# A change to a kernel

A Trainium2 kernel in raw Bass. Each change is traced through the code before it is run; then its result is given, and at the end why.

## The inputs

From the reference program:

~~~python
kernel_name = 'mk_adaln_d1_jaxref_r4_f7cf9a'
~~~

The reference program's inputs, by name, type and shape:

~~~text
L0_attn_x: float32 [4, 1024, 512]
L0_attn_ln1_g: float32 [512]
L0_attn_ln1_b: float32 [512]
L0_attn_ln2_g: float32 [512]
L0_attn_ln2_b: float32 [512]
L0_attn_tm_w: float32 [512]
L0_attn_tm_u: float32 [512]
L0_attn_tm_mu_r: float32 [512]
L0_attn_tm_mu_k: float32 [512]
L0_attn_tm_mu_v: float32 [512]
L0_attn_tm_Wr: float32 [512, 512]
L0_attn_tm_Wk: float32 [512, 512]
L0_attn_tm_Wv: float32 [512, 512]
L0_attn_tm_Wout: float32 [512, 512]
L0_attn_cm_mu_r: float32 [512]
L0_attn_cm_mu_k: float32 [512]
L0_attn_cm_Wr: float32 [512, 512]
L0_attn_cm_Wk: float32 [512, 512]
L0_attn_cm_Wv: float32 [512, 512]
L0_ffn_Wr: float32 [8, 512]
L0_ffn_Wg: float32 [8, 352, 512]
L0_ffn_Wu: float32 [8, 352, 512]
L0_ffn_Wd: float32 [8, 512, 352]
L0_ffn_Wsg: float32 [704, 512]
L0_ffn_Wsu: float32 [704, 512]
L0_ffn_Wsd: float32 [512, 704]
L0_c: float32 [4, 512]
L0_wmod: float32 [512, 3072]
~~~

## The kernel

This version passes the check below. Parts that the changes do not touch are left out, as marked.

~~~python
import math
from contextlib import ExitStack
import concourse.bass as bass
from concourse import mybir
ALU = mybir.AluOpType
ACT = mybir.ActivationFunctionType
AX = mybir.AxisListType
F32 = mybir.dt.float32
F32R = mybir.dt.float32r
I32 = mybir.dt.int32
P = 128
D = 512
# ... lines 13 to 15 left out
NT = N // P
TPB = T // P
EPS = 1e-5
E = 8
# ... lines 20 to 23 left out
R = 2 * P
# ... lines 25 to 27 left out
NJ = NPAIR + NSINGLE
FU = 15
SPLIT = 19
LAG = 4
STEPS = 2 * FU + LAG
# ... lines 33 to 37 left out
GROUPS = [(0, 8), (8, 8), (16, 8), (24, 4), (28, 4)]
GT = max(size for _, size in GROUPS)
assert all(n0 + size == n1 for (n0, size), (n1, _) in zip(GROUPS, GROUPS[1:] + [(NT, 0)]))
# ... lines 41 to 47 left out
    def done(self, n, name):
        return self.sem, n * len(self.at) + self.at[name]
# ... lines 50 to 52 left out
    def done(self, n, name):
        return self.sem_of[name], n + 1
class Tile:
    def __init__(self, pair, offset, count, first=0):
        self.pair, self.offset, self.count, self.first = pair, offset, count, first
        self.p = offset % 2
        self.n = offset if pair is None else 2 * pair + offset
        self.half = offset // 2 if pair is None else pair + offset // 2
    def back(self, d):
        return Tile(self.pair, self.offset - d, self.count, self.first)
    def real(self):
        return self.pair is not None or self.first <= self.offset < self.count
    def pairs_since(self, first):
        return Tile(self.pair, self.offset - first, NT // 2)
    def only(self, n):
        return self.pair is None and self.n == n
# ... lines 69 to 74 left out
assert sum(is_single(j) for j in range(NJ)) == NSINGLE and not is_single(NJ - 1)
EARLY0 = 2 * FU
ROUTED0 = 2 * SPLIT
LATE0 = ROUTED0 + NU
UNITS = 2 * NT + NU
class Unit:
    def __init__(self, u):
        self.u = u
        self.slot = u % 2
        self.routed = ROUTED0 <= u < LATE0
        self.early, self.late = u < ROUTED0, u >= LATE0
        if self.routed:
            k = u - ROUTED0
# ... lines 88 to 101 left out
    def first_late(self):
        return self.late and self.n == SPLIT
def slot_of(n):
    return (n - FU) % 2 if n < SPLIT else n % 2
def loads_of(n):
    if n < SPLIT:
        return (n - FU) // 2 + 1
    return len([m for m in range(FU, SPLIT) if slot_of(m) == slot_of(n)]) + (n - SPLIT) // 2 + 1
UNIT = {u: Unit(u) for u in range(EARLY0, UNITS)}
def units_of(j):
    if j < 0:
        return [ROUTED0 + j]
    if j < NJ:
        return [u for u in range(ROUTED0, LATE0) if UNIT[u].load == j]
# ... lines 116 to 118 left out
def split_places():
    hi_first, hi_middle, lo_before, lo_after = ({u: [] for u in UNIT} for _ in range(4))
    hi_first[ROUTED0 - 1].append((0, "gu"))
    lo_before[ROUTED0 - 1].append((0, "gu"))
    for j in range(NJ + 2):
# ... lines 124 to 131 left out
        elif alone:
# ... lines 133 to 144 left out
assert pieces_in_turn(HI_FIRST, HI_MIDDLE) == pieces_in_turn(LO_BEFORE, LO_AFTER)
# ... lines 146 to 148 left out
assert combined_at(NT // 2 - 1)[0] < NT
# ... lines 150 to 167 left out
    done = -lead
# ... lines 169 to 172 left out
        done = max(done, CHANNEL_UP_TO[n])
    for s in range(done, STEPS + 1):
        channel_step(Tile(None, s, NT))
def in_fused(v):
    return v.real() and v.n < 2 * FU
def group_of(n):
    return next(g for g, (n0, size) in enumerate(GROUPS) if n0 <= n < n0 + size)
def group_at(step, wait):
    for g, (n0, size) in enumerate(GROUPS):
# ... lines 182 to 187 left out
assert SCATTERED == list(range(24))
# ... lines 189 to 196 left out
def build(nc, io, out):
# ... lines 198 to 210 left out
    with ctx:
# ... lines 212 to 217 left out
        def flat(ap):
            return ap.rearrange("p a b -> p (a b)")
# ... lines 220 to 227 left out
        row_of_tile = tables.put("row_of_tile", [P, NJ], I32)
# ... lines 229 to 233 left out
        assert tables.at <= consts.at
# ... lines 235 to 240 left out
        shift = {name: after_vecs.put("shift_" + name, [P, 1, E]) for name in ("pair", "single")}
        single_from = after_vecs.put("single_from", [P, 1, E])
        assert after_vecs.at <= consts.at
# ... lines 244 to 293 left out
        assert first.at <= nc.sbuf_usable_end
        mod_rows = [ring[0:B, p, :] for ring in (h_t, hh, hin_t) for p in range(2)]
        gate_sign, gate_neg = xh[0:B, :], flat(diff1[0:B, :, :])
        second = Shelf(nc, w1_at)
# ... lines 298 to 316 left out
        second.at = max(second.at, w1_at + 8 * 4 * C * D + 4 * (2 * D + D + 8 * D))
# ... lines 318 to 338 left out
        assert second.at <= route_at
        routing = Shelf(nc, route_at)
        slots = routing.put("slots", [P, 2, NT], I32)
        w1 = routing.put("w1", [P, NT, 1])
        w2 = routing.put("w2", [P, NT, 1])
        route = {name: routing.put("route_" + name, [P, GT, E]) for name in ("iota", "ex", "sc", "oh1", "oh2")}
        slot_f = Shelf(nc, routing.at - 2 * 4 * GT * E).put("slot_f", [P, 2 * NT, 1])
        out_slots = Shelf(nc, routing.at - 4 * GT * E).put("out_slots", [P, 2, NT], I32)
        assert GT * E == 2 * NT
# ... lines 348 to 351 left out
        region = routing.put("region", [P, 1, E])
# ... lines 353 to 355 left out
        assert routing.at <= kept_at
# ... lines 357 to 361 left out
        assert made.at <= sc_at + 4 * 2 * D
# ... lines 363 to 372 left out
        assert third.at <= w1_at
# ... lines 374 to 376 left out
        assert fourth.at <= route_at
        temp = Shelf(nc, w2_at + 4 * RAW)
        count = {name: temp.put("count_" + name, [P, 1, E]) for name in ("total", "padded", "even", "paired", "single", "pair_end", "single_end")}
# ... lines 380 to 388 left out
        row_f = temp.put("row_f", [P, NJ, 1])
        assert temp.at <= w2_at + 4 * (2 * RAW - D)
# ... lines 391 to 474 left out
        tk_pe = steps("tk_pe", "turned", "cv")
# ... lines 476 to 492 left out
        pads_zero = sem("pads_zero")
        dn_pad = sem("dn_pad")
        raw_pad = sem("raw_pad")
        hid_pad = sem("hid_pad")
        route_vec = sem("route_vec")
        route_exp = sem("route_exp")
        route_pe = sem("route_pe")
        route_done = sem("route_done")
# ... lines 501 to 527 left out
            return [ap[:, c, :] for c in range(n)]
        def turn(pe, bank, rows):
            for c in range(C):
                last = pe.transpose(bank[:, c * P:(c + 1) * P], rows[:, c * P:(c + 1) * P], ident[:])
            return last
        def bank_chunks(bank):
            return bank[:].rearrange("p (c t) -> p c t", c=C)
        PS_R, PS_K, PS_T1, PS_O, PS_TR = psum[0:5]
        PS_V = psum[5:7]
        PS_R2, PS_T23, PS_K2, PS_TK = psum[0], psum[2], psum[4], psum[6]
        PS_CV = PS_K2
        PS_LG = psum[3][:, F:F + 16]
        PS_RANK = psum[3][:, F + 16:F + 16 + (GT + 1) * E].rearrange("p (t e) -> p t e", e=E)
        def mod_t_ready(t):
            batch = t.n // TPB
            return mod_t_in[batch % 2], 16 * (batch // 2) + 16
        def wait_h_rows(eng):
            for p in range(2):
                eng.wait_ge(h_out[p], 16 * (NT // 2))
        MOD_AT = [1, 2, 7, 8, 9, 14]
        MOD_DONE = MOD_AT[-1]
# ... lines 549 to 554 stand in the diff
        def load_raw_gu(sp, i, gu_rows):
            sp.dma_start(raw[i][:, 0:C * GU], gu_rows).then_inc(raw_gu_in[i], 16)
        def load_raw_dn(sp, i, dn_rows):
            whole = FK - 1
            sp.dma_start(raw[i][:, C * GU:C * GU + whole * D].rearrange("p (k d) -> p k d", k=whole),
                         dn_rows[0:whole * P, :].rearrange("(k p) d -> p k d", p=P)).then_inc(raw_dn_in[i], 16)
            sp.dma_start(raw[i][0:F - whole * P, C * GU + whole * D:RAW],
                         dn_rows[whole * P:F, :]).then_inc(raw_dn_in[i], 16)
        def wait_a2(eng):
            eng.wait_ge(*lg_vec.done(NT - 1, "copied"))
            for p in range(2):
                eng.wait_ge(xres_out[p], 16 * (NT // 2))
                eng.wait_ge(h3_out[p], 16 * (NT // 2))
        def wait_routed(eng):
            for p in range(2):
                eng.wait_ge(ys_out[p], 16 * len(range(p, NU, 2)))
        PS_X, PS_G, PS_U, PS_H, PS_RT, PS_Y = psum[0], psum[1:3], psum[3:5], psum[5], psum[6], psum[7]
        block = ctx.enter_context(nc.Block())
        @block.sync
        def _(sp):
            names = ["ln1_g", "ln1_b", "ln2_g", "ln2_b", "mu_r", "mu_k", "mu_v", "mu_r2", "mu_k2"]
# ... lines 576 to 600 left out
            for b in range(B):
                sp.dma_start(flat(mod1[:, b]), mod_d[b, 0:2 * D].partition_broadcast(P)).then_inc(mod1_in, 16)
# ... lines 603 to 615 left out
            def load_x(t):
                if t.pair is None and t.n < 3:
                    return
                row = sp.snap(t.n * P) if t.pair is not None else t.n * P
# ... lines 620 to 622 left out
            def store_h(t):
                row = sp.snap(t.n * P) if t.pair is not None else t.n * P
# ... lines 625 to 631 left out
            def load_hin(t):
                row = sp.snap(t.n * P) if t.pair is not None else t.n * P
# ... lines 634 to 637 left out
            def store_x2(t):
                row = sp.snap(t.n * P) if t.pair is not None else t.n * P
                sp.wait_ge(*x2_vec.done(t.n, "x2"))
                sp.dma_start(x2_d[bass.ds(row, P), :], hin_t[:, t.p, :]).then_inc(x2_out[t.p], 16)
            def load_x2(t):
                row = sp.snap(t.n * P) if t.pair is not None else t.n * P
# ... lines 644 to 655 left out
            def load_shared_gu(i):
                sp.dma_start(flat(gu_in[i][:]), io["sh_gu"][i]).then_inc(sw_in[i], 16)
# ... lines 658 to 665 left out
            def load_shared(t):
                if t.pair is None and t.n == 0:
                    for i in range(2):
                        load_shared_gu(i)
                if t.pair is None and t.n == 1:
# ... lines 671 to 674 left out
                if t.pair is None and t.n == 2 * TPB + LAG + 1:
                    sp.wait_ge(*base_vec.done(TPB - 1, "gated"))
                    load_gb(1)
            def later_x2(t):
                if t.pair is not None or t.n >= 2:
# ... lines 680 to 715 left out
            def store_rs(v):
                if not 0 < v.n < 2 * FU or v.p:
# ... lines 718 to 720 left out
                sp.wait_ge(*base_vec.done(tile, "base"))
                sp.dma_start(xres_d[row:row + P, :], rs_t[:]).then_inc(rs_out, 16)
            def load_scattered(n):
                if n == 0:
                    sp.wait_ge(route_ones, 2)
                    sp.wait_ge(route_const, 4)
                if n >= 2:
                    sp.wait_ge(sc_out[n % 2], 32 * (n // 2))
                sp.wait_ge(h3_out[n % 2], 16 * (n // 2) + 16)
                sp.dma_start(sc_rows[:, n % 2, :], h3_d[n * P:(n + 1) * P, :]).then_inc(sc_in[n % 2], 16)
            def load_next_scattered(t):
                for n in scattered_at(t.n + 1):
                    load_scattered(n)
            lead, _, channel_step = in_turn((load_mod, 0), (load_x2r, 0), (load_xr, 0), (load_shared, 0), (load_rs, LAG),
                                            (store_xres, 1), (store_h3, 1), (later_x2, -4), (store_rs, LAG))
            def channel_step_and_rows(t):
                if t.only(0):
                    sp.wait_ge(*rkv_pe.done(NT - 1, "v"))
                    sp.wait_ge(zero_out, 16 * (SPARE // P))
                channel_step(t)
                load_next_scattered(t)
# ... lines 742 to 753 stand in the diff
                order = n - FU
                if order >= 2:
                    sp.wait_ge(sr_in[order % 2], 16 * (order // 2))
                sp.dma_start(base[:, n, :], xres_d[n * P:(n + 1) * P, :]).then_inc(sr_in[order % 2], 16)
            expert_of = {}
            def load_gu(j):
                if j >= 2:
                    sp.wait_ge(*rw_lo_vec.done(j - 2, "gu_lo"))
                if j >= NJ:
                    load_raw_gu(sp, j % 2, io["sh_gu"][j - NJ])
                    return
                column = table_column(j)
                expert_of[j] = sp.value_load(eid[0:1, column:column + 1], min_val=0, max_val=E - 1)
                load_raw_gu(sp, j % 2, io["ex_gu"][bass.ds(expert_of[j], 1)].rearrange("a p c -> (a p) c"))
            def load_dn(j):
                if j >= 2:
                    sp.wait_ge(*rw_lo_vec.done(j - 2, "dn_lo"))
                if j >= NJ:
                    load_raw_dn(sp, j % 2, io["sh_dn"][j - NJ])
                else:
                    load_raw_dn(sp, j % 2, io["ex_dn"][bass.ds(expert_of[j], 1)].rearrange("a f d -> (a f) d"))
# ... lines 775 to 795 stand in the diff
                j, half = UNIT[ROUTED0 + k].load, UNIT[ROUTED0 + k].half
                column = table_column(j)
                first = sp.value_load(row_of_tile[0:1, column:column + 1], min_val=0,
                                      max_val=XS_ROWS - (P if is_single(j) else R))
                if k >= 2:
                    sp.wait_ge(*x_pe.done(k - 2, "turned"))
                sp.dma_start(ex_x[:, k % 2, :], xs_d[bass.ds(first + half * P, P), :]).then_inc(ex_in[k % 2], 16)
            sp.wait_ge(h3T_out, 16 * NT)
            sp.wait_ge(pad_out, 16 * E)
            for p in range(2):
                sp.wait_ge(sc_out[p], 32 * 13)
            sp.wait_ge(sc_last_out, 32 * (NT - 26))
            for k in range(3):
                load_rows(k)
            sp.wait_ge(rs_out, 16 * FU)
            def load_base(n):
                if n >= 2:
                    sp.wait_ge(fb_in[n % 2], 16 * (n // 2))
                sp.dma_start(base[:, n, :], xres_d[n * P:(n + 1) * P, :]).then_inc(fb_in[n % 2], 16)
            def routed_step(unit):
                if unit.k + 3 < NU:
                    load_rows(unit.k + 3)
                if unit.begins and unit.load < FU:
                    load_base(unit.load)
                elif unit.begins and SPLIT <= unit.load < NT:
                    load_residual(unit.load)
# ... lines 822 to 826 left out
            for u in range(ROUTED0, LATE0):
# ... lines 828 to 839 left out
        def _(pool):
# ... lines 841 to 894 left out
            def scatter(n):
                pool.wait_ge(route_vec, (group_of(n) + 1) * ROUTE_OPS)
                pool.wait_ge(sc_in[n % 2], 16 * (n // 2) + 16)
                for k in range(2):
                    pool.indirect_dma_start(xs_d, bass.IndirectOffsetOnAxis(ap=slots[:, k, n:n + 1], axis=0),
# ... lines 900 to 903 left out
            def route_consts(t):
# ... lines 905 to 912 left out
                pool.tensor_copy(region[:, 0, :], region_i[:]).then_inc(route_const, 1)
# ... lines 914 to 927 left out
            pool.memset(y_rows[:, 0, :], 0.0).then_inc(pads_zero, 1)
# ... lines 929 to 934 left out
            def scatter_last(n):
                pool.wait_ge(route_vec, (group_of(n) + 1) * ROUTE_OPS)
                pool.wait_ge(sc_last_in[n // 30], 64 if n < 30 else 32)
                for k in range(2):
                    pool.indirect_dma_start(xs_d, bass.IndirectOffsetOnAxis(ap=slots[:, k, n:n + 1], axis=0),
# ... lines 940 to 947 left out
            for pair in range(NT // 2):
                for k, (rows, arrived) in enumerate(((cb_y1, y1_in), (cb_y2, y2_in))):
                    if pair >= 2:
                        pool.wait_ge(*(cb_vec.done(pair - 2, "both") if k else cb_act.done(pair - 2, "first")))
                    for a in range(2):
                        n = 2 * pair + a
                        pool.indirect_dma_start(rows[:, pair % 2, a, :], None, ys_d,
                                                bass.IndirectOffsetOnAxis(ap=out_slots[:, k, n:n + 1], axis=0)
                                                ).then_inc(arrived[pair % 2], 16)
        @block.scalar
        def _(act):
            act.wait_ge(c_in, 16)
            act.activation(cT[:], cT[:], ACT.Silu).then_inc(silu_c, 1)
            for i, w in enumerate(ORDER):
# ... lines 962 to 964 left out
                act.activation(flat(hi[w][:]), staged[i], ACT.Copy).then_inc(wsplit_hi, 1)
# ... lines 966 to 989 left out
            def rwhi(t):
# ... lines 991 to 993 left out
                act.activation(flat(rw_hi[:]), PS_TR[:], ACT.Copy).then_inc(rw_act.sem, 1)
# ... lines 995 to 1015 left out
            def k2_of(t):
                if t.back(1).real():
                    act.wait_ge(*tk_pe.done(t.back(1).n, "turned"))
# ... lines 1019 to 1022 left out
            def k2hi(t):
                if t.back(1).real():
                    act.wait_ge(*tk_pe.done(t.back(1).n, "cv"))
                act.wait_ge(*tk_pe.done(t.n, "turned"))
                act.activation(flat(k2_hi[:]), PS_TK[:], ACT.Copy).then_inc(tk_act.sem, 1)
            def h3hi(t):
# ... lines 1029 to 1032 left out
                act.activation(flat(h3_hl[:, 0]), PS_T23[:], ACT.Copy).then_inc(t3_act.sem, 1)
# ... lines 1034 to 1038 left out
            def shared_hi(t):
                if t.pair is None and 1 <= t.n <= 2:
                    i = t.n - 1
                    act.wait_ge(sw_in[i], 16)
                    act.activation(flat(gu_hi[i][:]), flat(gu_in[i][:]), ACT.Copy).then_inc(sh_split_hi, 1)
                if t.pair is None and 3 <= t.n <= 4:
# ... lines 1045 to 1047 left out
                    act.activation(flat(dn_hi[i][:]), flat(dn_in[i][:]), ACT.Copy).then_inc(sh_split_hi, 1)
            def hidhi(u, follows=True):
# ... lines 1050 to 1052 left out
                act.activation(flat(hid_hi[:]), PS_H[:, 0:FK * P], ACT.Copy).then_inc(u_act.sem, 1)
# ... lines 1054 to 1065 left out
            def first_turned(t):
                if t.pair is None and t.n == LAG - 1:
# ... lines 1068 to 1072 left out
            def silu_of(v):
# ... lines 1074 to 1078 left out
                if v.n == 2 * FU - 1:
                    load_turned(FU + 1)
                else:
                    fused_turned(v.half + 1)
                if v.n == 2 * FU - 3:
                    act.wait_ge(*xh2_vec.done(NT - 1, "xhat"))
                    load_turned(FU)
# ... lines 1086 to 1090 left out
            def route_exp_of(g):
                if g is not None:
                    ex = route["ex"][:, 0:GROUPS[g][1], :]
                    act.wait_ge(route_vec, g * ROUTE_OPS + ROUTE_LESS_MAX)
                    act.activation(ex, ex, ACT.Exp).then_inc(route_exp, 1)
# ... lines 1096 to 1104 left out
            def routed_x_hi(k):
                if k >= 2:
                    act.wait_ge(*u_pe.done(ROUTED0 + k - 2, "up"))
                else:
                    act.wait_ge(*u_pe.done(max(u for u in UNIT if UNIT[u].early and UNIT[u].x_slot == k), "up"))
                act.wait_ge(*x_pe.done(k, "turned"))
                act.activation(flat(ex_x_hi[k % 2]), PS_X[:], ACT.Copy).then_inc(x_act.sem, 1)
            def expert_hi(j, part):
                if part == "gu":
                    act.wait_ge(*u_pe.done(LAST_OF[j - 2], "up"))
                    act.wait_ge(raw_gu_in[j % 2], 16 * (j // 2) + 16)
                    act.activation(flat(gu_hi[j % 2][:]), raw[j % 2][:, 0:C * GU], ACT.Copy).then_inc(rw_hi_act.sem, 1)
                else:
                    act.wait_ge(*u_pe.done(LAST_OF[j - 2], "down"))
                    act.wait_ge(raw_dn_in[j % 2], 32 * (j // 2) + 32)
                    act.activation(flat(dn_hi[j % 2][:]), raw[j % 2][:, C * GU:RAW], ACT.Copy).then_inc(rw_hi_act.sem, 1)
            def store_y(k):
                j, half = UNIT[ROUTED0 + k].load, UNIT[ROUTED0 + k].half
                column = table_column(j)
                first = NPAIR * R + (column - NPAIR) * P if is_single(j) else column * R + half * P
                act.wait_ge(*y_row_vec.done(k, "y"))
                act.dma_start(ys_d[first:first + P, :], y_rows[:, k % 2, :]).then_inc(ys_out[k % 2], 16)
# ... lines 1127 to 1138 stand in the diff
                unit = UNIT[u]
                for piece in HI_FIRST[u]:
                    expert_hi(*piece)
                if unit.k + 1 < NU:
                    routed_x_hi(unit.k + 1)
                hidhi(u - 1)
                for piece in HI_MIDDLE[u]:
                    expert_hi(*piece)
                silu(u, unit.slot)
                if unit.k >= NU - 2:
                    load_turned(SPLIT + unit.k - (NU - 2))
                if unit.k >= 2:
                    store_y(unit.k - 2)
            def first_product(q):
                p = q % 2
                if q >= 2 and q - 2 < COMBINED_FIRST:
                    act.wait_ge(final_out[p], 16 * (q // 2))
                elif q >= 2:
                    act.wait_ge(*cb_vec.done(q - 2, "out"))
                else:
                    act.wait_ge(*rw_lo_vec.done(NJ + 1, "dn_lo"))
# ... lines 1160 to 1180 left out
        def _(dve):
            def split_lo(i):
                w = ORDER[i]
                dve.wait_ge(wsplit_hi, i + 1)
                dve.tensor_tensor(flat(lo[w][:]), staged[i], flat(hi[w][:]).bitcast(F32),
# ... lines 1186 to 1215 left out
            def split_staged(t):
                if t.pair is None and t.n == 0:
# ... lines 1218 to 1220 left out
            def split_last(t):
                if t.pair is None and t.n == 0:
# ... lines 1223 to 1241 left out
            def h_of(t):
# ... lines 1243 to 1245 left out
                elif t.n == 0:
# ... lines 1247 to 1294 left out
            def rwlo(t):
                dve.wait_ge(*rw_act.done(t.n, "rw_hi"))
                dve.tensor_tensor(flat(rw_lo[:]), PS_TR[:], flat(rw_hi[:]).bitcast(F32),
# ... lines 1298 to 1339 left out
            def k2lo(t):
                dve.wait_ge(*tk_act.done(t.n, "k2_hi"))
                dve.tensor_tensor(flat(k2_lo[:]), PS_TK[:], flat(k2_hi[:]).bitcast(F32),
                                  ALU.subtract).then_inc(tk_vec.sem, 1)
            def y_of(t):
                dve.wait_ge(*tk_pe.done(t.n, "cv"))
# ... lines 1346 to 1378 left out
            def h3lo(t):
                dve.wait_ge(*t3_act.done(t.n, "h3_hi"))
                dve.tensor_tensor(flat(h3_hl[:, 1]), PS_T23[:], flat(h3_hl[:, 0]).bitcast(F32),
# ... lines 1382 to 1388 left out
            def pads(t):
                if t.pair is None and t.n == 0:
# ... lines 1391 to 1393 left out
                if t.pair is None and t.n == 2:
# ... lines 1395 to 1398 left out
            def shared_lo(t):
                if t.pair is None and 2 <= t.n <= 3:
                    i = t.n - 2
                    dve.wait_ge(sh_split_hi, i + 1)
                    dve.tensor_tensor(flat(gu_lo[i][:]), flat(gu_in[i][:]), flat(gu_hi[i][:]).bitcast(F32),
                                      ALU.subtract).then_inc(sh_split_lo, 1)
                if t.pair is None and 4 <= t.n <= 5:
                    i = t.n - 4
                    dve.wait_ge(sh_split_hi, i + 3)
                    dve.tensor_tensor(flat(dn_lo[i][:]), flat(dn_in[i][:]), flat(dn_hi[i][:]).bitcast(F32),
# ... lines 1409 to 1412 left out
            def hidlo_rows(u):
                dve.wait_ge(*u_act.done(u, "hid_hi"))
                dve.tensor_tensor(flat(hid_lo[:]), PS_H[:, 0:FK * P], flat(hid_hi[:]).bitcast(F32),
# ... lines 1416 to 1436 left out
            taken = [0]
            def link(instruction):
                taken[0] += 1
                instruction.then_inc(route_vec, 1)
                dve.wait_ge(route_vec, taken[0])
            def less_max(g):
                n0, size = GROUPS[g]
                mx, ex = row["mx"][:, 0:size, :], route["ex"][:, 0:size, :]
                dve.wait_ge(*lg_vec.done(n0 + size - 1, "copied"))
                link(dve.tensor_reduce(mx[:, :, 0], logits[:, n0:n0 + size, :], AX.X, ALU.max))
                link(dve.tensor_tensor(ex, logits[:, n0:n0 + size, :], mx.to_broadcast([P, size, E]), ALU.subtract))
                assert taken[0] == g * ROUTE_OPS + ROUTE_LESS_MAX
            def best(size, w, one_hot):
                scores, tmp, iota = route["sc"][:, 0:size, :], route["ex"][:, 0:size, :], route["iota"][:, 0:size, :]
# ... lines 1451 to 1456 left out
            def softmax_and_first(g):
                n0, size = GROUPS[g]
                ex, total, rec = route["ex"][:, 0:size, :], row["sum"][:, 0:size, :], row["rec"][:, 0:size, :]
                dve.wait_ge(route_exp, g + 1)
                link(dve.tensor_reduce(total[:, :, 0], ex, AX.X, ALU.add))
                link(dve.reciprocal(rec, total))
                link(dve.tensor_tensor(route["sc"][:, 0:size, :], ex, rec.to_broadcast([P, size, E]), ALU.mult))
                dve.wait_ge(route_const, 4)
                best(size, w1[:, n0:n0 + size, :], route["oh1"][:, 0:size, :])
            def second(g):
                n0, size = GROUPS[g]
                scores, oh1, oh2 = (flat(route[name][:, 0:size, :]) for name in ("sc", "oh1", "oh2"))
                link(dve.scalar_tensor_tensor(scores, oh1, -2.0, scores, ALU.mult, ALU.add))
                best(size, w2[:, n0:n0 + size, :], route["oh2"][:, 0:size, :])
                link(dve.tensor_tensor(flat(hot[:, GT - size:GT, :]), oh1, oh2, ALU.add))
                assert taken[0] == g * ROUTE_OPS + ROUTE_HOT
            def row_slots(g):
                n0, size = GROUPS[g]
                pos, tmp, sums = route["sc"][:, 0:size, :], route["ex"][:, 0:size, :], row["s1"][:, 0:size, :]
# ... lines 1476 to 1478 left out
                assert taken[0] == g * ROUTE_OPS + ROUTE_RANK
                for k, name in enumerate(("oh1", "oh2")):
                    link(dve.tensor_tensor(tmp, route[name][:, 0:size, :], pos, ALU.mult))
                    link(dve.tensor_reduce(sums[:, :, 0], tmp, AX.X, ALU.add))
                    link(dve.tensor_copy(slots[:, k, n0:n0 + size], sums[:, :, 0]))
                assert taken[0] == (g + 1) * ROUTE_OPS
# ... lines 1485 to 1494 left out
            def one_step(t):
                if t.only(-1):
                    wait_h_rows(dve)
                    dve.wait_ge(const_ready, CONSTS + 1)
                for stage_of, lag in ((logits_out, 3), (routing(3, row_slots), None), (routing(0, less_max), None),
                                      (first_col_2, -1), (x3, 1), (gated, 1), (xres, 1), (mixes_2, -1), (fused_hidlo, LAG), (mix_lo_2, -1),
                                      (stats_3, 1), (moments_3, 1), (fused_hid, LAG), (k2lo, 0), (h3lo, 2),
                                      (routing(1, softmax_and_first), None), (routing(2, second), None),
                                      (scaled_3, 1), (h3_of, 1), (stats_2, -3), (moments_2, -3), (xhat_2, -2),
                                      (fused_base, LAG), (pads, 0), (shared_lo, 0), (hot_pad, 0), (y_of, 0)):
                    s = t if lag is None else t.back(lag)
                    if lag is None or s.real():
                        stage_of(s)
            joined(3, time_lag, time_step, one_step)
            for i in range(2):
                dve.memset(raw[i][F % P:P, RAW - D:RAW], 0.0).then_inc(raw_pad, 1)
            def running(values, out):
                link(dve.tensor_tensor(summed[:], upto[:], values[:].to_broadcast([P, E, E]), ALU.mult))
                link(dve.tensor_reduce(out[:, 0, :], summed[:], AX.X, ALU.add))
            def expert_tables():
                total, padded, even, paired = (count[name] for name in ("total", "padded", "even", "paired"))
                pair_end = count["pair_end"]
                iota = route["iota"][:, 0:1, :]
                link(dve.tensor_tensor(upto[:], iota.to_broadcast([P, E, E]),
# ... lines 1519 to 1524 stand in the diff
                link(dve.tensor_scalar(even_i[:], count_i[:], -R, None, ALU.bitwise_and))
                link(dve.tensor_copy(even[:, 0, :], even_i[:]))
                running(even, pair_end)
                link(dve.tensor_scalar(pair_end[:], pair_end[:], float(NPAIR * R), None, ALU.min))
# ... lines 1529 to 1535 stand in the diff
                running(single, single_end)
                link(dve.tensor_scalar(step_single[:], padded[:], -1.0, float(REGION), ALU.mult, ALU.add))
                link(dve.tensor_tensor(step_single[:, :, 0:E - 1], step_single[:, :, 0:E - 1], paired[:, :, 1:E], ALU.add))
                link(dve.tensor_scalar(step_single[:, :, E - 1:E], step_single[:, :, E - 1:E], float(SPARE_PAIRS * R), None,
                                       ALU.add))
                dve.wait_ge(table_const, 1)
                for ends, steps_of, p0, p1 in ((pair_end, step_pair, 0, NPAIR), (single_end, step_single, NPAIR, NJ)):
                    here = [P, p1 - p0, E]
# ... lines 1544 to 1549 stand in the diff
                link(dve.tensor_reduce(row_f[:, :, 0], steps_below[:], AX.X, ALU.add))
# ... lines 1551 to 1556 stand in the diff
                link(dve.tensor_tensor(single_from[:], region[:], paired[:], ALU.add))
                link(dve.tensor_scalar(begin_single[:], begin_single[:], float(NPAIR * R), None, ALU.add))
                link(dve.tensor_tensor(begin_single[:], begin_single[:], pair_end[:], ALU.subtract))
                link(dve.tensor_tensor(begin_pair[:, :, 1:E], single_end[:, :, 0:E - 1], padded[:, :, 0:E - 1], ALU.subtract))
# ... lines 1561 to 1581 stand in the diff
            def hid_of(u):
                dve.wait_ge(*u_pe.done(u - 2, "turned"))
                hid_rows(u, UNIT[u].slot, UNIT[u].slot)
            def base_of(n):
                if n == FU:
                    dve.wait_ge(mod3_in, 16 * B)
                dve.wait_ge(*u_pe.done(2 * n + 1 + (0 if n < SPLIT else NU), "down"))
                dve.wait_ge(*base_vec.done(n - 1, "base"))
                dve.tensor_tensor(gated_t[:], PS_Y[:], mod3[:, n // TPB, :], ALU.mult).then_inc(base_vec.sem, 1)
                order = n - FU
                dve.wait_ge(sr_in[order % 2], 16 * (order // 2) + 16)
                if n >= 2 * COMBINED_FIRST:
                    dve.wait_ge(*cb_vec.done(n // 2, "out"))
                dve.wait_ge(*base_vec.done(n, "gated"))
                dve.tensor_tensor(base[:, n, :], base[:, n, :], gated_t[:], ALU.add).then_inc(base_vec.sem, 1)
            def x_lo(k):
                dve.wait_ge(*x_act.done(k, "hi"))
                dve.tensor_tensor(flat(ex_x_lo[k % 2]), PS_X[:], flat(ex_x_hi[k % 2]).bitcast(F32),
                                  ALU.subtract).then_inc(x_vec.sem, 1)
            def expert_lo(j, part):
                w_hi, w_lo = (gu_hi, gu_lo) if part == "gu" else (dn_hi, dn_lo)
                cols = slice(0, C * GU) if part == "gu" else slice(C * GU, RAW)
                dve.wait_ge(*rw_hi_act.done(j, part + "_hi"))
                dve.tensor_tensor(flat(w_lo[j % 2][:]), raw[j % 2][:, cols], flat(w_hi[j % 2][:]).bitcast(F32),
                                  ALU.subtract).then_inc(rw_lo_vec.sem, 1)
            def y_of_unit(k):
                if k >= 2:
                    dve.wait_ge(ys_out[k % 2], 16 * (k // 2))
                dve.wait_ge(*u_pe.done(ROUTED0 + k, "down"))
                dve.tensor_copy(y_rows[:, k % 2, :], PS_Y[:]).then_inc(y_row_vec.sem, 1)
# ... lines 1612 to 1628 stand in the diff
                if unit.k + 1 < NU:
                    x_lo(unit.k + 1)
                hidlo_rows(u - 1)
                for piece in LO_BEFORE[u]:
                    expert_lo(*piece)
                hid_of(u)
                for piece in LO_AFTER[u]:
                    expert_lo(*piece)
                if unit.k:
                    y_of_unit(unit.k - 1)
                else:
                    base_of(SPLIT - 1)
            def weighted(q):
                p = q % 2
                dve.wait_ge(y2_in[p], 32 * (q // 2) + 32)
                dve.wait_ge(*cb_act.done(q, "first"))
                for a in range(2):
                    last = dve.scalar_tensor_tensor(cb_out[:, p, a, :], cb_y2[:, p, a, :], w2[:, 2 * q + a, :],
                                                    cb_out[:, p, a, :], ALU.mult, ALU.add)
                last.then_inc(cb_vec.sem, 1)
                dve.wait_ge(*cb_vec.done(q, "both"))
# ... lines 1650 to 1652 left out
            def combined(q):
# ... lines 1654 to 1656 left out
                if q >= COMBINED_FIRST:
                    for n in range(2 * q, 2 * q + 2):
                        order = n - FU
# ... lines 1660 to 1664 left out
            for u in range(LATE0, UNITS):
                unit = UNIT[u]
                pairs = [q for q in range(NT // 2) if combined_at(q) == (unit.n, unit.half)]
                if unit.n == SPLIT + 1 and not unit.half:
                    for k in range(2):
                        dve.wait_ge(fb_in[k], 16 * len(range(k, FU, 2)))
# ... lines 1671 to 1691 left out
        def _(pe):
# ... lines 1693 to 1710 left out
            def r(t):
                if t.back(1).real():
                    pe.wait_ge(*sr_act.done(t.back(1).n, "sr"))
                if t.pair is None and t.n == 0:
# ... lines 1715 to 1760 left out
            def tk(t):
# ... lines 1762 to 1764 left out
                turn(pe, PS_TK, k2_t).then_inc(tk_pe.sem, 1)
            def cv(t):
                pe.wait_ge(*post2_act.done(t.n, "relu"))
                pe.wait_ge(*tk_vec.done(t.n, "k2_lo"))
                product(pe, PS_CV[:], chunks_of(k2_hi), chunks_of(k2_lo), chunks_of(hi["v2"]),
                        chunks_of(lo["v2"])).then_inc(tk_pe.sem, 1)
# ... lines 1771 to 1802 left out
            def fused_up(v):
# ... lines 1804 to 1818 left out
                if g is not None:
                    pe.wait_ge(route_vec, g * ROUTE_OPS + ROUTE_RANK)
# ... lines 1821 to 1831 left out
            def rank(g):
                n0, size = GROUPS[g]
                first = GT - size
                pe.wait_ge(route_ones, 2)
                pe.wait_ge(route_vec, g * ROUTE_OPS + ROUTE_HOT)
# ... lines 1837 to 1853 left out
            lead, _, before_rank = in_turn((later_r2, 0), (k2, 0), (fused_up, LAG), (tk, 0), (t3, 2), (fused_down, LAG), (cv, 0))
# ... lines 1855 to 1867 left out
            def up(u):
# ... lines 1869 to 1873 left out
                elif not unit.half:
# ... lines 1875 to 1877 left out
                if u == EARLY0:
                    pe.wait_ge(*lg_vec.done(NT - 1, "copied"))
                    pe.wait_ge(*u_vec.done(2 * FU - 1, "hid"))
                elif u == EARLY0 + 1:
                    pe.wait_ge(*t3_vec.done(NT - 1, "h3_lo"))
                    pe.wait_ge(*y_vec.done(NT - 1, "y"))
                else:
                    pe.wait_ge(*u_vec.done(u - 2, "hid"))
                    if u == EARLY0 + 2:
                        pe.wait_ge(route_vec, (len(GROUPS) - 1) * ROUTE_OPS + ROUTE_RANK)
# ... lines 1888 to 1896 left out
            def down(u):
                unit = UNIT[u]
                if unit.routed:
                    if unit.k:
                        pe.wait_ge(*y_row_vec.done(unit.k - 1, "y"))
                    else:
                        pe.wait_ge(*base_vec.done(SPLIT - 1, "gated"))
                    if unit.begins:
                        pe.wait_ge(*rw_lo_vec.done(unit.load, "dn_lo"))
                elif not unit.half:
                    if u != LATE0:
                        pe.wait_ge(*base_vec.done(unit.n - 1, "gated"))
                    else:
                        pe.wait_ge(*y_row_vec.done(NU - 1, "y"))
                if unit.first_late():
                    pe.wait_ge(*rw_lo_vec.done(NJ + unit.half, "dn_lo"))
                pe.wait_ge(*u_vec.done(u, "hid_lo"))
                rows_down(unit.weights, unit.routed or not unit.half, unit.routed or unit.half == 1)
            def turn_rows(k):
                if k:
                    pe.wait_ge(*x_vec.done(k - 1, "lo"))
                pe.wait_ge(ex_in[k % 2], 16 * (k // 2) + 16)
                turn(pe, PS_X, ex_x[:, k % 2, :]).then_inc(x_pe.sem, 1)
# ... lines 1920 to 1925 stand in the diff
                    fused_last_down(u - 1)
                    continue
                if u == EARLY0 + 1:
# ... lines 1929 to 1936 stand in the diff
    import numpy as np
    import concourse.bacc as bacc
    from concourse.bass_utils import run_bass_kernel_spmd as run
    def a(name):
        return np.asarray(inputs["L0_" + name])
    arrays = {"x": a("attn_x"), "cT": a("c").T, "wmod": a("wmod"), "u": a("attn_tm_u"), "wrT": a("ffn_Wr").T}
    for mine, name in (("ln1_g", "ln1_g"), ("ln1_b", "ln1_b"), ("ln2_g", "ln2_g"), ("ln2_b", "ln2_b"),
                       ("mu_r", "tm_mu_r"), ("mu_k", "tm_mu_k"), ("mu_v", "tm_mu_v"), ("mu_r2", "cm_mu_r"),
                       ("mu_k2", "cm_mu_k")):
        arrays[mine] = a("attn_" + name)
    for mine, name in (("w_r", "tm_Wr"), ("w_k", "tm_Wk"), ("w_v", "tm_Wv"), ("w_o", "tm_Wout"), ("w_r2", "cm_Wr"),
                       ("w_k2", "cm_Wk"), ("w_v2", "cm_Wv")):
        arrays[mine] = a("attn_" + name).T
    def gate_up(gate, up):
        both = np.concatenate([gate.transpose(0, 2, 1), up.transpose(0, 2, 1)], axis=2)
        return both.reshape(-1, C, P, GU).transpose(0, 2, 1, 3).reshape(-1, P, C * GU)
    arrays["sh_gu"] = gate_up(a("ffn_Wsg").reshape(2, F, D), a("ffn_Wsu").reshape(2, F, D))
    arrays["sh_dn"] = a("ffn_Wsd").T.reshape(2, F, D)
    arrays["ex_gu"] = gate_up(a("ffn_Wg"), a("ffn_Wu"))
    arrays["ex_dn"] = a("ffn_Wd").transpose(0, 2, 1)
    arrays = {name: np.ascontiguousarray(v) for name, v in arrays.items()}
# ... lines 1958 to 1964 left out
~~~

## The check

Each version is built for the chip and then run in the instruction-level simulator with its race detector on. The run must end, and the outputs must be finite and agree with the reference within bounds. A version can fail by a data race, a semaphore race, a deadlock, NaN or inf, wrong values, a read of memory that it has not written, or a refusal by the build. The simulator fills memory that was never written with NaN and refuses most reads of bytes that still belong to an earlier tile.

## Change 1, to the kernel above

~~~diff
--- before.py
+++ after.py
@@ -549,6 +549,8 @@
         CONSTS = 5
         ROUTE_OPS = 25
         ROUTE_LESS_MAX, ROUTE_HOT, ROUTE_RANK = 2, 17, 19
+        PAD_ROWS_AT = len(GROUPS) * ROUTE_OPS + 3
+        SHIFTS_AT = PAD_ROWS_AT + 35
         def bridge(dve, which, reached):
             dve.wait_ge(*reached)
             dve.tensor_copy(bridge_col[:, which:which + 1], eps[:])
@@ -742,12 +744,7 @@
             joined(lead, time_lag, time_step, channel_step_and_rows)
             def load_last_scattered(n):
                 sp.dma_start(last_rows(n), h3_d[n * P:(n + 1) * P, :]).then_inc(sc_last_in[n // 30], 16)
-            wait_a2(sp)
-            for n in range(24, 26):
-                load_scattered(n)
-            for n in range(26, 30):
-                load_last_scattered(n)
-            sp.wait_ge(raw_pad, 2)
+            sp.wait_ge(*tk_pe.done(NT - 1, "cv"))
             for b in range(B):
                 sp.dma_start(mod3[:, b, :], mod_d[b, 5 * D:6 * D].partition_broadcast(P)).then_inc(mod3_in, 16)
             def load_residual(n):
@@ -775,21 +772,31 @@
             def pad_rows(e):
                 first = sp.value_load(pad_row[0:1, e:e + 1], min_val=e * REGION, max_val=e * REGION + N)
                 sp.dma_start(xs_d[bass.ds(first, P), :], y_rows[:, 0, :]).then_inc(pad_out, 16)
+            wait_a2(sp)
+            for n in range(24, 26):
+                load_scattered(n)
+            for n in range(26, 30):
+                load_last_scattered(n)
             for n in range(FU, FU + 2):
                 load_residual(n)
             sp.wait_ge(*base_vec.done(FU - 1, "base"))
             sp.dma_start(xres_d[(FU - 1) * P:FU * P, :], rs_t[:]).then_inc(rs_out, 16)
-            for n in range(FU + 2, SPLIT):
-                load_residual(n)
+            sp.wait_ge(pads_zero, 1)
+            sp.wait_ge(route_vec, PAD_ROWS_AT)
+            for e in range(E // 2):
+                pad_rows(e)
             for n in range(30, NT):
                 sp.wait_ge(sc_out[n % 2], 32 * 13)
                 load_last_scattered(n)
+            for e in range(E // 2, E):
+                pad_rows(e)
+            sp.wait_ge(raw_pad, 2)
             sp.wait_ge(route_done, 1)
             load_gu(0)
             load_dn(0)
-            sp.wait_ge(pads_zero, 1)
-            for e in range(E):
-                pad_rows(e)
+            for n in range(FU + 2, SPLIT):
+                load_residual(n)
+            sp.wait_ge(route_vec, SHIFTS_AT)
             load_gu(1)
             load_dn(1)
             def load_rows(k):
@@ -1127,12 +1134,13 @@
             for u in range(EARLY0, ROUTED0):
                 unit = UNIT[u]
                 hidhi(u - 1)
+                if u == ROUTED0 - 1:
+                    routed_x_hi(0)
                 for piece in HI_FIRST[u]:
                     expert_hi(*piece)
                 silu(u, unit.slot)
                 if unit.half and unit.n + 2 < SPLIT:
                     load_turned(unit.n + 2)
-            routed_x_hi(0)
             act.wait_ge(h3T_out, 16 * NT)
             expert_hi(0, "dn")
             for u in range(ROUTED0, LATE0):
@@ -1519,6 +1527,7 @@
                                        route["iota"][:, 0, :].unsqueeze(2).to_broadcast([P, E, E]), ALU.is_le))
                 link(dve.tensor_tensor(total[:], carry[:], region[:], ALU.subtract))
                 link(dve.tensor_copy(pad_row[:], carry[:, 0, :]))
+                assert taken[0] == PAD_ROWS_AT
                 link(dve.tensor_scalar(count_i[:], total[:, 0, :], float(P - 1), None, ALU.add))
                 link(dve.tensor_scalar(count_i[:], count_i[:], -P, None, ALU.bitwise_and))
                 link(dve.tensor_copy(padded[:, 0, :], count_i[:]))
@@ -1529,7 +1538,7 @@
                 link(dve.tensor_copy(paired[:], pair_end[:]))
                 link(dve.tensor_tensor(paired[:, :, 1:E], pair_end[:, :, 1:E], pair_end[:, :, 0:E - 1], ALU.subtract))
                 link(dve.tensor_scalar(step_pair[:], paired[:], -1.0, float(REGION), ALU.mult, ALU.add))
-            def tile_tables():
+            def tile_ends():
                 padded, paired, single = (count[name] for name in ("padded", "paired", "single"))
                 pair_end, single_end = count["pair_end"], count["single_end"]
                 link(dve.tensor_tensor(single[:], padded[:], paired[:], ALU.subtract))
@@ -1544,6 +1553,8 @@
                     link(dve.tensor_tensor(below[:, p0:p1, :], ends[:].to_broadcast(here), first_row[:, p0:p1, :], ALU.is_le))
                     link(dve.tensor_tensor(steps_below[:, p0:p1, :], below[:, p0:p1, :], steps_of[:].to_broadcast(here),
                                            ALU.mult))
+            def tile_tables():
+                paired = count["paired"]
                 link(dve.tensor_reduce(eid_f[:, :, 0], below[:], AX.X, ALU.add))
                 link(dve.tensor_scalar(eid_f[:], eid_f[:], float(E - 1), None, ALU.min))
                 link(dve.tensor_copy(eid[:], eid_f[:, :, 0]))
@@ -1551,6 +1562,10 @@
                 link(dve.tensor_tensor(row_f[:, :, 0], row_f[:, :, 0], first_row[:, :, 0], ALU.add))
                 link(dve.tensor_tensor(row_f[:, NPAIR:NJ, :], row_f[:, NPAIR:NJ, :],
                                        paired[:, :, 0:1].to_broadcast([P, NSINGLE, 1]), ALU.add))
+                dve.tensor_copy(row_of_tile[:], row_f[:, :, 0]).then_inc(route_done, 1)
+            def slot_shifts():
+                padded, paired, single = (count[name] for name in ("padded", "paired", "single"))
+                pair_end, single_end = count["pair_end"], count["single_end"]
                 begin_pair, begin_single = shift["pair"], shift["single"]
                 link(dve.tensor_tensor(begin_pair[:], pair_end[:], paired[:], ALU.subtract))
                 link(dve.tensor_tensor(begin_single[:], single_end[:], single[:], ALU.subtract))
@@ -1561,21 +1576,26 @@
                 link(dve.tensor_scalar(begin_pair[:, :, 1:E], begin_pair[:, :, 1:E], -1.0, -float(NPAIR * R + REGION),
                                        ALU.mult, ALU.add))
                 link(dve.tensor_tensor(begin_pair[:, :, 1:E], begin_pair[:, :, 1:E], pair_end[:, :, 0:E - 1], ALU.add))
-                dve.tensor_copy(row_of_tile[:], row_f[:, :, 0]).then_inc(route_done, 1)
-            def result_slots():
+                assert taken[0] == SHIFTS_AT, taken[0]
+            every = [P, 2 * NT, E]
+            def slots_past(which):
                 past = y_rows[:, 1, :].rearrange("p (n e) -> p n e", e=E)
-                every = [P, 2 * NT, E]
-                link(dve.tensor_copy(slot_f[:, :, 0], flat(slots[:])))
-                for froms, name, added in ((region, "pair", "sc"), (single_from, "single", "ex")):
+                if which == 0:
+                    link(dve.tensor_copy(slot_f[:, :, 0], flat(slots[:])))
+                for froms, name, added in (((region, "pair", "sc"), (single_from, "single", "ex"))[which],):
                     link(dve.tensor_tensor(past, slot_f[:].to_broadcast(every), froms[:].to_broadcast(every), ALU.is_ge))
                     link(dve.tensor_tensor(past, past, shift[name][:].to_broadcast(every), ALU.mult))
                     link(dve.tensor_reduce(flat(route[added][:]), past, AX.X, ALU.add))
+            def first_slots():
+                slots_past(0)
+            def result_slots():
+                slots_past(1)
                 for added in ("sc", "ex"):
                     link(dve.tensor_tensor(slot_f[:, :, 0], slot_f[:, :, 0], flat(route[added][:]), ALU.add))
                 dve.tensor_copy(flat(out_slots[:]), slot_f[:, :, 0]).then_inc(slots_done, 1)
             LAST = len(GROUPS) - 1
-            BEFORE_HID = {0: (softmax_and_first, second), 2: (expert_tables,), 3: (result_slots,)}
-            AFTER_HID = {1: (row_slots,), 2: (tile_tables,)}
+            BEFORE_HID = {0: (softmax_and_first, second), 2: (expert_tables,), 3: (tile_tables,), 4: (first_slots,)}
+            BEHIND_HID = {1: (row_slots,), 2: (tile_ends,), 3: (slot_shifts,), 4: (result_slots,)}
             def pieces(table, u):
                 for piece in table.get(u - EARLY0, ()):
                     piece(*([LAST] if piece in (softmax_and_first, second, row_slots) else []))
@@ -1612,17 +1632,18 @@
             for u in range(EARLY0, ROUTED0):
                 unit = UNIT[u]
                 hidlo_rows(u - 1)
+                if u == ROUTED0 - 1:
+                    x_lo(0)
                 pieces(BEFORE_HID, u)
                 for piece in LO_BEFORE[u]:
                     expert_lo(*piece)
                 hid_of(u)
+                pieces(BEHIND_HID, u)
                 if not unit.half:
                     if unit.n == FU:
                         base_fused(FU - 1, 2 * FU - 1, True)
                     else:
                         base_of(unit.n - 1)
-                pieces(AFTER_HID, u)
-            x_lo(0)
             expert_lo(0, "dn")
             for u in range(ROUTED0, LATE0):
                 unit = UNIT[u]
@@ -1920,6 +1941,8 @@
             for u in range(EARLY0, UNITS):
                 if ROUTED0 <= u < LATE0 - 1:
                     turn_rows(u + 1 - ROUTED0)
+                elif u == ROUTED0 - 1:
+                    turn_rows(0)
                 turn_hid(u - 1)
                 up(u)
                 if u == EARLY0:
@@ -1929,8 +1952,6 @@
                     pe.wait_ge(*u_vec.done(EARLY0, "hid"))
                     rank(len(GROUPS) - 1)
                 down(u - 1)
-                if u == ROUTED0 - 1:
-                    turn_rows(0)
             turn_hid(UNITS - 1)
             down(UNITS - 1)
 def kernel(**inputs):
~~~

### Trace

1. Hunks in order.
 - Constants: PAD_ROWS_AT and SHIFTS_AT, two counts of `route_vec`.
 - SP after `joined`: the `mod3` loads now wait on `tk_pe` "cv" instead of `wait_a2` plus `raw_pad`.
 - SP later: `wait_a2`, scattered loads, residuals 15 and 16, rs store, pad rows 0 to 3, rows 30 and 31, pad rows 4 to 7, `raw_pad`, `route_done`, loads for j=0, residuals 17 and 18, SHIFTS_AT, loads for j=1.
 - ACT: `routed_x_hi(0)` moves inside u=37.
 - DVE: `tile_tables` splits into `tile_ends`, `tile_tables` and `slot_shifts`; `result_slots` splits in two; BEHIND_HID runs before the base work; `x_lo(0)` moves inside u=37.
 - PE: `turn_rows(0)` (bank psum[0]) moves to the head of u=37.

2. The counts. GROUPS has 5 entries and ROUTE_OPS is 25, so 125 links precede `expert_tables`. `upto` is 126, `total` 127, `pad_row` 128 = PAD_ROWS_AT. Then two `count_i` and `padded` give 131; `even_i` and `even` 133; `running` 135; min 136; `paired` twice 138; `step_pair` 139. `tile_ends`: `single` 140, `running` 142, three `step_single` 145, two trips of two links 149. `tile_tables`: three eid links 152, `row_f` reduce 153, two adds 155. `slot_shifts`: `begin_pair` and `begin_single` 157, `single_from` 158, `begin_single` twice 160, `begin_pair` three times 163. SHIFTS_AT is 128+35 = 163. Both asserts hold.

3. Does SP read `pad_row` and `eid` after they are written? `link` increments on the instruction itself, so `sp.wait_ge(route_vec, PAD_ROWS_AT)` is met only once the copy to `pad_row` completed. `eid` is link 152, and DVE waits for it before issuing the `row_of_tile` copy that raises `route_done`. `load_gu(0)` sits behind `route_done`. Closed.

4. Is the memory under raw[1] still in use when it is loaded? `temp = Shelf(nc, w2_at + 4 * RAW)` puts the count vectors from there up to `2 * RAW - D`, which is consistent with raw[1]. `route_done` now fires before `slot_shifts`, which still reads `pair_end`, `single_end`, `paired`, `single` and `padded`. `load_gu(0)` fills raw[0], one RAW lower. `load_gu(1)` comes after `sp.wait_ge(route_vec, SHIFTS_AT)`, the last link of `slot_shifts`. The later slot pieces read `slots`, `slot_f`, `region`, `single_from`, `shift`, `route` and y_rows[:,1]; `single_from` and `shift` come from `after_vecs`, `slots` and `region` from `routing`. The wait covers exactly the lost order.

5. The `raw_pad` wait moved. The raw memsets touch `RAW - D:RAW`; SP still has `sp.wait_ge(raw_pad, 2)` before `load_gu(0)`. What lost that order is `mod3` and residuals 15 and 16. The residual loads follow `wait_a2`, which waits for `xres_out` on both parities, so the DRAM rows have landed. Copied(31) comes from `logits_out`, lag 3, at step 34; behind it DVE has the routing stages and the memsets, while the fused tiles (n at most 29, lag 4) ended at step 33. The routing buffers stay live beside `base` loads in both versions, through u=33 before and through u=34 now. Nothing printed conflicts.

6. `mod3` now waits only for cv(31). Which bytes does it cover? The placement is in lines left out. After cv(31) the v2 high and low weights have no reader, which fits a placement over them, but it cannot be proved. The first reader is `base_of(FU)` with `mod3_in` at 16*B, unaffected.

7. Pad rows and scatters. Pads 0 to 3 no longer follow `sc_out >= 32*13`, so they may overlap scatters 24 to 25 in xs_d. Are the rows disjoint? `pad_row` is the final `carry`, the end of each expert's tokens, taken after group 4; scattered tokens lie below it. The old order already let pads run beside the last scatters, for `sc_last_out` is waited on only afterwards. The source y_rows[:,0] is guarded by `pads_zero`; its next writer, `y_of_unit(0)`, needs down(38), which needs the row loads behind `pad_out >= 16*E`. Closed.

8. Deadlock over residuals. `base_of(15)` at u=32 needs `sr_in[0]` 16; SP issues it before waiting for 128. `base_of(16)` is at u=34. `base_of(17)` at u=36 needs `sr_in[0]` 32; SP gets there after 128 (u=32), `sc_out`, `raw_pad` and `route_done` (u=33, BEFORE_HID). Order 2 waits for `sr_in[0]` 16 and order 3 for `sr_in[1]` 16, both supplied by tiles 15 and 16. No chain reaches past u=33. The rs store needs base(14), at u=30, as before.

9. Does moving the pieces before the base work block PE? At u=31 `row_slots(4)` needs `rank(4)`, which PE issues after hid(30), with no need of DVE past u=31. up(32) waits for 119 links, reached in `row_slots`. At u=32 `tile_ends` needs only `table_const` from elsewhere. PE down(32) waits for gated(15), which follows. Closed.

10. u=37. PE `turn_rows(0)` needs `ex_in[0]` 16. SP reaches `load_rows(0)` after SHIFTS_AT (u=33), `h3T_out`, `pad_out`, `sc_out` and `sc_last_out`. Pool's last scatters need 125 links and rows 30 and 31, which SP has issued. `load_rows(2)` waits for x_pe(0), which needs only the first load. `h3T_out` by ACT: between the old and new places ACT issues only expert_hi and silu, as `load_turned` at u=37 needs 18+2 < 19. No cycle.

11. Slots and banks at u=37. Tile 18 has slot (18-15)%2 = 1, tile 17 slot 0, so `routed_x_hi(0)` waits for up(35). PE up(37) reads slot 1, while ACT and DVE write slot 0; `x_lo(0)` waits for `x_act`, hence also for up(35). PS_X is psum[0]; the early units use banks 1 to 5 and 7 by the PS_G, PS_U, PS_H and PS_Y names. `turn_rows(1)` waits for x_lo(0), so PE and the readers of bank 0 stay apart, as the Trainium skill's PSUM page requires per bank and quadrant. `routed_x_hi(1)` at u=38 waits for up(37).

12. Waits at u=37: ACT's hidhi(36) needs turned(36), which follows `turn_rows(0)` on PE; DVE hidlo(36), then x_lo(0), expert_lo(0,"gu") with ACT's expert_hi waiting for up(36). PE up(37) wants hid(35), down(36) wants hid_lo(36) and gated(17), all earlier on DVE. It drains. `x_pe`, `x_act` and `x_vec` are separate from the `u_` counters, so no count shifts.

13. The slot split. `slots_past(0)` fills "sc" from `region`, `slots_past(1)` fills "ex" from `single_from`, each with its own shift; `slot_f` is unchanged until both sums are added. This is the same arithmetic, and each reuse of `past` is linked. `single_from` (158) and the shifts (163) precede u=34.

14. No fault survives. The riskiest new access is the raw[1] load beside `slot_shifts`, closed by `sp.wait_ge(route_vec, SHIFTS_AT)`; the residual doubt is the unseen placement of `mod3`. The forecast is a pass.

Verdict before the run: it passes the check (chance of passing: 86 in 100).

### Result

The version passed the check. It also gave the right result on a Trainium2 chip.

## Why change 1 passed

A near version failed with a data race:

~~~text
RaceCondition: Single-core race (core 0)
WRITE(raw1_180) without proper synchronization with prior op READ(count_pair_end_190) which is DVE instruction #2021, but this WRITE is only synchronized with DVE instructions through #2015. The current op is SDMA packets on HWDGE queue of SP (qSPDynamicHW) engines 0,1,2,3,4,5,6,7,8,9,10,11,12,13,14,15 (#435 on engine 0).
Prior Instruction I-10397 : DVE TensorTensor wait:S[route_vec]>=159 out=[dt.float32@shift_single_64_set:[[8, 128], [1, 8]]] in=[dt.float32@shift_single_64_set:[[8, 128], [1, 8]], dt.float32@count_pair_end_190_set:[[8, 128], [1, 8]]] op=AluOpType.subtract  update:S[route_vec]++1
[cut]
~~~

From that version to this one:

~~~diff
--- before.py
+++ after.py
@@ -551,4 +551,5 @@
         ROUTE_LESS_MAX, ROUTE_HOT, ROUTE_RANK = 2, 17, 19
         PAD_ROWS_AT = len(GROUPS) * ROUTE_OPS + 3
+        SHIFTS_AT = PAD_ROWS_AT + 35
         def bridge(dve, which, reached):
             dve.wait_ge(*reached)
@@ -796,4 +797,5 @@
             for n in range(FU + 2, SPLIT):
                 load_residual(n)
+            sp.wait_ge(route_vec, SHIFTS_AT)
             load_gu(1)
             load_dn(1)
@@ -1575,4 +1577,5 @@
                                        ALU.mult, ALU.add))
                 link(dve.tensor_tensor(begin_pair[:, :, 1:E], begin_pair[:, :, 1:E], pair_end[:, :, 0:E - 1], ALU.add))
+                assert taken[0] == SHIFTS_AT, taken[0]
             every = [P, 2 * NT, E]
             def slots_past(which):
~~~

The change raises `route_done` before `slot_shifts`, while SP still fills both raw buffers. `slot_shifts` reads `pair_end`, `single_end`, `paired`, `single` and `padded`. These lie in `temp = Shelf(nc, w2_at + 4 * RAW)`, memory that raw[1] also uses. Before the change, the `row_of_tile` copy that raises `route_done` came after the shift arithmetic, so that one wait protected `load_gu(1)`.

Now `sp.wait_ge(route_vec, SHIFTS_AT)` does so. SHIFTS_AT is 125 + 3 + 35 = 163, and the last link of `slot_shifts` is number 163. `link` raises `route_vec` on the completion of each instruction.

The near version lacks that wait. Its message names a write of `raw1_180` by SP's queue against a DVE read of `count_pair_end_190`. The reader waits for 159 and raises the count to 160: it is `begin_single - pair_end`, inside `slot_shifts`. SP was ordered only through DVE #2015, and the read is #2021. The point it was ordered to is likely the `route_done` copy.

The deciding rule is the checker's, shown by the message and the code: a DMA write needs a semaphore path from another engine's earlier reads of the same bytes. The near version on a chip: not run.

The trace in hindsight. The forecast was right. Step 4 decided it: it named the lost order between `slot_shifts` and raw[1] and the wait that restores it. Step 2 recounts correctly to 128 and 163. Step 4 inferred the placement of raw[1] from the shelf arithmetic, and the near version's message confirms that overlap. Steps 5 and 6 rested on unseen placements of `base` and `mod3`; the pass shows the checker found no conflict there, and the chip run gave the right result. Step 11 took the early units' banks from printed names, with the product lines left out.

To carry over. When a completion signal is moved ahead of part of the work it used to follow, list the buffers that the remaining work still reads and check that each DMA which overwrites them waits for the last of those reads.
